# A change to a kernel

A Trainium2 kernel in Tile for eight cores. Each change is traced through the code before it is run; then its result is given, and at the end why.

## The inputs

From the reference program:

~~~python
kernel_name = 'mk_xattn_seq_d1_seqx_r4_6f484b'
~~~

The reference program's inputs, by name, type and shape, before any split over the cores:

~~~text
x: bfloat16 [16, 256, 256]
ctx_1024: bfloat16 [16, 256, 256]
L0_xattn_sa_wq: bfloat16 [256, 256]
L0_xattn_sa_bq: bfloat16 [256]
L0_xattn_sa_wk: bfloat16 [256, 256]
L0_xattn_sa_bk: bfloat16 [256]
L0_xattn_sa_wv: bfloat16 [256, 256]
L0_xattn_sa_bv: bfloat16 [256]
L0_xattn_sa_wo: bfloat16 [256, 256]
L0_xattn_sa_bo: bfloat16 [256]
L0_xattn_ca_wq: bfloat16 [256, 256]
L0_xattn_ca_bq: bfloat16 [256]
L0_xattn_ca_wk: bfloat16 [256, 256]
L0_xattn_ca_bk: bfloat16 [256]
L0_xattn_ca_wv: bfloat16 [256, 256]
L0_xattn_ca_bv: bfloat16 [256]
L0_xattn_ca_wo: bfloat16 [256, 256]
L0_xattn_ca_bo: bfloat16 [256]
L0_xattn_ln1_g: bfloat16 [256]
L0_xattn_ln1_b: bfloat16 [256]
L0_xattn_ln2_g: bfloat16 [256]
L0_xattn_ln2_b: bfloat16 [256]
L0_xattn_ln3_g: bfloat16 [256]
L0_xattn_ln3_b: bfloat16 [256]
L0_xattn_router_w: bfloat16 [256, 8]
L0_xattn_router_b: bfloat16 [8]
L0_xattn_e_w1: bfloat16 [8, 256, 1024]
L0_xattn_e_b1: bfloat16 [8, 1024]
L0_xattn_e_w2: bfloat16 [8, 1024, 256]
L0_xattn_e_b2: bfloat16 [8, 256]
~~~

## The kernel

This version passes the check below. Parts that the changes do not touch are left out, as marked.

~~~python
from concourse import bass, mybir
import concourse.tile as tile
from concourse.libnrt import PhysicalAddress, get_dma_mask_from_physical, logical_to_physical_core_id
from concourse.masks import make_identity
F32 = mybir.dt.float32
BF = mybir.dt.bfloat16
F16 = mybir.dt.float16
I32 = mybir.dt.int32
U32 = mybir.dt.uint32
ACT = mybir.ActivationFunctionType
ALU = mybir.AluOpType
AX = mybir.AxisListType
ET = mybir.EngineType
H, HD, D, FF, E = 16, 16, 256, 1024, 8
SHIFT = 20.0
REC_LO, REC_HI = 1e-30, 1e28
def input_shard_spec():
    c = ("core_a", "core_b", "hbm")
    return {"x": (c, None, None), "ctx_1024": (c, None, None)}
def kernel(tc, ins, outs):
    nc = tc.nc
    P = 128
    NT = 4
    T = NT * P
    NS = 2 * T
    out = outs[0]
    I = lambda n: ins["L0_xattn_" + n]
    import contextlib
    with contextlib.ExitStack() as st:
        cp = st.enter_context(tc.sbuf_pool(name="const", bufs=1))
        wk = st.enter_context(tc.sbuf_pool(name="work", bufs=2))
        aps = contextlib.ExitStack()
        pa = aps.enter_context(tc.psum_pool(name="psa", bufs=2))
        ident = cp.tile([P, P], BF, name="ident")
        make_identity(nc, ident[:])
        ones = cp.tile([P, P], BF, name="ones")
        nc.vector.memset(ones[:], 1.0)
        msk = cp.tile([P, 8], F32, name="msk")
        nc.vector.memset(msk[:], 1.0)
        nc.gpsimd.affine_select(out=msk[:], in_=msk[:], compare_op=ALU.is_ge, fill=0.0, base=0,
                                pattern=[[-HD, 8]], channel_multiplier=1)
        nc.gpsimd.affine_select(out=msk[:], in_=msk[:], compare_op=ALU.is_ge, fill=0.0, base=HD - 1,
                                pattern=[[HD, 8]], channel_multiplier=-1)
        mhalf = cp.tile([P, 2], F32, name="mhalf")
        nc.vector.memset(mhalf[:], -0.5)
        shiftc = cp.tile([P, 1], F32, name="shiftc")
        nc.vector.memset(shiftc[:], -SHIFT)
        e0 = cp.tile([P, P], BF, name="e0")
        nc.vector.memset(e0[:], 0.0)
        nc.vector.memset(e0[0:1, :], 1.0)
        def load_w(name, eng):
            t = cp.tile([P, 2, D], BF, name="w_" + name)
            eng.dma_start(out=t[:], in_=I(name).rearrange("(a p) f -> p a f", p=P))
            return t
        x_sb = cp.tile([P, NT, D], BF, name="in_x")
        c_sb = cp.tile([P, NT, D], BF, name="in_c")
        xv = ins["x"].rearrange("b (i p) d -> p b i d", p=P)
        cv = ins["ctx_1024"].rearrange("b (i p) d -> p b i d", p=P)
        W = {}
        bc = {}
        def load_bc(n, eng, width=D):
            t = cp.tile([P, width], BF, name="bc_" + n)
            eng.dma_start(out=t[:], in_=I(n)[:].partition_broadcast(P))
            bc[n] = t
        cols0 = cp.tile([4, P], BF, name="cols0")
        colsA = cp.tile([12, P], BF, name="colsA")
        colsB = cp.tile([64, P], BF, name="colsB")
        def load_col(t, j, n, eng):
            eng.dma_start(out=t[2 * j:2 * j + 2, :], in_=I(n).rearrange("(a p) -> a p", p=P))
        nc.sync.dma_start(out=x_sb[:, 0:2], in_=xv[:, 0])
        W["sa_wq"] = load_w("sa_wq", nc.scalar)
        nc.sync.dma_start(out=x_sb[:, 2:4], in_=xv[:, 1])
        W["sa_wk"] = load_w("sa_wk", nc.scalar)
        load_col(cols0, 0, "sa_bq", nc.sync)
        load_col(cols0, 1, "sa_bk", nc.sync)
        W["sa_wv"] = load_w("sa_wv", nc.sync)
        load_bc("sa_bv", nc.sync)
        nc.sync.dma_start(out=c_sb[:, 0:2], in_=cv[:, 0])
        nc.sync.dma_start(out=c_sb[:, 2:4], in_=cv[:, 1])
        for j, n in enumerate(["ca_bq", "ca_bk", "ln1_g", "ln1_b", "ln2_g", "ln2_b"]):
            load_col(colsA, j, n, nc.gpsimd if j % 2 else nc.sync)
        W["ca_wk"] = load_w("ca_wk", nc.sync)
        W["sa_wo"] = load_w("sa_wo", nc.sync)
        load_bc("sa_bo", nc.sync)
        W["ca_wv"] = load_w("ca_wv", nc.sync)
        load_bc("ca_bv", nc.sync)
        for n in ["ca_wq", "ca_wo"]:
            W[n] = load_w(n, nc.sync)
        for n in ["ca_bo", "ln3_g", "ln3_b"]:
            load_bc(n, nc.sync)
        load_bc("router_b", nc.sync, E)
        nc.sync.dma_start(out=colsB[:], in_=I("e_b1").rearrange("e (a p) -> (e a) p", p=P))
        rw = cp.tile([P, 2, E], BF, name="rw")
        nc.sync.dma_start(out=rw[:], in_=I("router_w").rearrange("(a p) e -> p a e", p=P))
        b2 = cp.tile([E, D], BF, name="b2")
        nc.sync.dma_start(out=b2[:], in_=I("e_b2")[:, :])
        w1 = [cp.tile([P, 2, FF], BF, name=f"w1_{e}") for e in range(E)]
        w2 = [cp.tile([P, 8, D], BF, name=f"w2_{e}") for e in range(E)]
        st.enter_context(tc.manual_schedule(engines={ET.PE, ET.Activation, ET.DVE, ET.Pool}))
        ident16 = cp.tile([P, P], F16, name="ident16")
        nc.gpsimd.tensor_copy(ident16[:], ident[:])
        tri = cp.tile([P, P], BF, name="tri")
        nc.gpsimd.affine_select(out=tri[:], in_=ones[:], compare_op=ALU.is_gt, fill=0.0,
                                base=0, pattern=[[1, P]], channel_multiplier=-1)
        iota_s = cp.tile([P, T], F16, name="iota_s")
        nc.gpsimd.iota(iota_s[:], pattern=[[1, T]], base=1, channel_multiplier=0,
                       allow_small_or_imprecise_dtypes=True)
        iota_e = cp.tile([P, E], F32, name="iota_e")
        nc.gpsimd.iota(iota_e[:], pattern=[[1, E]], base=0, channel_multiplier=0,
                       allow_small_or_imprecise_dtypes=True)
        sid = cp.tile([P, NS // P], F32, name="sid")
        nc.gpsimd.iota(sid[:], pattern=[[P, NS // P]], base=1, channel_multiplier=1,
                       allow_small_or_imprecise_dtypes=True)
        colS = cp.tile([P, 4], F32, name="colS")
        colA = cp.tile([P, 12], F32, name="colA")
        colB = cp.tile([P, 64], F32, name="colB")
        CB = {"sa_bq": 0, "sa_bk": 2, "ca_bq": 4, "ca_bk": 6, "ln1_g": 8, "ln1_b": 10, "ln2_g": 12, "ln2_b": 14}
        def col(n, g):
            k = CB[n] + g
            return colS[:, k:k + 1] if k < 4 else colA[:, k - 4:k - 3]
        def cols_T(src, n, dst):
            ps = pa.tile([P, n], BF, name="pcol", tag="M")
            nc.tensor.transpose(ps[:], src[:], ident[:n, :n])
            nc.vector.tensor_copy(dst[:], ps[:])
        def pair_T(src, dst, b, act=False):
            ps = pa.tile([P, 2, 2, P], BF, name="tp", tag="M")
            for i in range(2):
                for a in range(2):
                    nc.tensor.transpose(ps[:, a, i, :], src[:, 2 * b + i, a * P:(a + 1) * P], ident[:])
            o = dst[:, :, b * 256:(b + 1) * 256]
            i = ps[:].rearrange("p a i t -> p a (i t)")
            if act:
                nc.scalar.copy(o, i)
            else:
                nc.vector.tensor_copy(o, i)
        def proj_T(wt, srcT, g, tsl, dst, bias, act=False):
            n = tsl.stop - tsl.start
            ps = pa.tile([P, 512], F32, name="pj", tag="M")
            for a in range(2):
                nc.tensor.matmul(ps[:, :n], lhsT=wt[:, a, g * P:(g + 1) * P], rhs=srcT[:, a, tsl],
                                 start=(a == 0), stop=(a == 1))
            if act:
                nc.scalar.activation(dst, ps[:, :n], ACT.Identity, bias=bias)
            else:
                nc.vector.tensor_scalar(out=dst, in0=ps[:, :n], scalar1=bias, scalar2=None, op0=ALU.add)
        def proj_V(wt, srcT, V, bv, b):
            ps = pa.tile([P, 2, D], F32, name="pv", tag="M")
            for i in range(2):
                for a in range(2):
                    nc.tensor.matmul(ps[:, i, :], lhsT=srcT[:, a, (2 * b + i) * P:(2 * b + i + 1) * P],
                                     rhs=wt[:, a, :], start=(a == 0), stop=(a == 1))
            nc.vector.tensor_tensor(out=V[:, 2 * b:2 * b + 2, :, 0:HD],
                                    in0=ps[:].rearrange("p i (h e) -> p i h e", h=H),
                                    in1=bv[:].rearrange("p (h e) -> p h e", h=H).unsqueeze(1).to_broadcast(
                                        [P, 2, H, HD]), op=ALU.add)
        att = contextlib.ExitStack()
        ap_ = att.enter_context(tc.sbuf_pool(name="attn", bufs=1))
        xT = ap_.tile([P, 2, T], BF, name="xT")
        cT = ap_.tile([P, 2, T], BF, name="cT")
        Qs = ap_.tile([P, 2, T], BF, name="Qs")
        Qc = ap_.tile([P, 2, T], BF, name="Qc")
        Kb = [ap_.tile([P, 2, T], BF, name=f"Kb{k}") for k in range(2)]
        Ks = ap_.tile([P, H, T], BF, name="Ks")
        Kc32 = ap_.tile([P, H, T // 2], F32, name="Kc")
        Kc = Kc32[:].bitcast(BF)
        Vs = ap_.tile([P, NT, H, HD + 1], BF, name="Vs")
        Vc = ap_.tile([P, NT, H, HD + 1], BF, name="Vc")
        x1T = ap_.tile([P, 2, T], BF, name="x1T")
        recs = cp.tile([P, 2 * NT, H], F32, name="recs")
        x2 = cp.tile([P, NT, D], BF, name="x2")
        x2T = cp.tile([P, 2, T], BF, name="x2T")
        nc.gpsimd.memset(Vs[:, :, :, HD:HD + 1], 1.0)
        nc.gpsimd.memset(Vc[:, :, :, HD:HD + 1], 1.0)
        nc.gpsimd.memset(Kc32[:], 0.0)
        yst32 = [cp.tile([P, 2, T // 2], F32, name=f"yst{k}") for k in range(3)]
        yst = [t[:].bitcast(BF) for t in yst32]
        def mask_K(K, kb, h):
            nc.vector.tensor_scalar(out=K[:, h, :], in0=kb[:, h // 8, :], scalar1=msk[:, h % 8:h % 8 + 1],
                                    scalar2=None, op0=ALU.mult)
        def spread_K():
            v = Kc.rearrange("p (g j) t -> p j g t", j=8)
            for j in range(8):
                r = slice(HD * j, HD * j + HD)
                nc.sync.dma_start(out=v[r, j], in_=Kb[1][r, :, :])
            load_experts()
        def load_experts():
            for e in range(E):
                nc.sync.dma_start(out=w1[e][:], in_=I("e_w1")[e].rearrange("(a p) f -> p a f", p=P))
                nc.sync.dma_start(out=w2[e][:], in_=I("e_w2")[e].rearrange("(a p) d -> p a d", p=P))
        ORDER = (1, 3, 0, 2)
        class Post:
            def __init__(self, i, O, wo, bo, res, g, bb, dstT, tail):
                self.__dict__.update(i=i, O=O, wo=wo, bo=bo, res=res, g=g, bb=bb, dstT=dstT, tail=tail,
                                     ps=None, mv=None)
                rec = recs[:, ORDER.index(i) + (0 if wo is W["sa_wo"] else NT), :]
                nc.vector.reciprocal(rec, O[:, :, HD])
                self.on = wk.tile([P, D], BF, name="on")
                nc.vector.tensor_tensor(out=self.on[:].rearrange("p (h e) -> p h e", h=H), in0=O[:, :, 0:HD],
                                        in1=rec.unsqueeze(2).to_broadcast([P, H, HD]), op=ALU.mult)
            def tr(self):
                self.oT = wk.tile([P, 2, P], BF, name="oT")
                ps = pa.tile([P, 2, P], BF, name="tp", tag="S" if self.tail else "M")
                for a in range(2):
                    nc.tensor.transpose(ps[:, a, :], self.on[:, a * P:(a + 1) * P], ident[:])
                nc.vector.tensor_copy(self.oT[:], ps[:])
            def pre(self):
                if self.ps is None:
                    self.ps = pa.tile([P, D], F32, name="pw", tag="O" if self.tail else "M")[:]
                nc.tensor.matmul(self.ps, lhsT=e0[:], rhs=bc[self.bo][:], start=True, stop=False)
                self.res(self.ps, self.i)
            def wo_(self):
                self.pre()
                for a in range(2):
                    nc.tensor.matmul(self.ps, lhsT=self.oT[:, a, :], rhs=self.wo[:, a, :],
                                     start=False, stop=(a == 1))
                if self.mv is None:
                    self.mv = wk.tile([P, 2], F32, name="mv", tag="mvt" if self.tail else "mv")
                    self.rstd = wk.tile([P, 1], F32, name="rstd", tag="rst" if self.tail else "rstd")
                stats = wk.tile([P, 6], F32, name="stats")
                nc.vector.bn_stats(stats[:], self.ps)
                nc.vector.bn_aggr(self.mv[:], stats[:])
                nc.vector.tensor_scalar(out=self.rstd[:], in0=self.mv[:, 1:2], scalar1=1e-5, scalar2=None,
                                        op0=ALU.add)
                nc.gpsimd.tensor_tensor(out=self.rstd[:], in0=self.rstd[:], in1=mhalf[:, 0:1], op=ALU.pow)
            def z_(self):
                self.z = wk.tile([P, D], BF, name="z")
                nc.vector.tensor_scalar(out=self.z[:], in0=self.ps, scalar1=self.mv[:, 0:1],
                                        scalar2=self.rstd[:], op0=ALU.subtract, op1=ALU.mult)
            def trz(self):
                if self.tail:
                    pss = [pa.tile([P, P], BF, name="tz", tag="S")[:] for a in range(2)]
                else:
                    t = pa.tile([P, 2, P], BF, name="tz", tag="M")
                    pss = [t[:, a, :] for a in range(2)]
                for a in range(2):
                    nc.tensor.transpose(pss[a], self.z[:, a * P:(a + 1) * P], ident[:])
                for a in range(2):
                    o = self.dstT[:, a, self.i * P:(self.i + 1) * P]
                    if self.tail and a == 0:
                        nc.scalar.activation(o, pss[a], ACT.Identity, bias=col(self.bb, a), scale=col(self.g, a))
                    else:
                        nc.vector.tensor_scalar(out=o, in0=pss[a], scalar1=col(self.g, a), scalar2=col(self.bb, a),
                                                op0=ALU.mult, op1=ALU.add)
        def res_sa(ps, i):
            nc.tensor.matmul(ps, lhsT=ident[:], rhs=x_sb[:, i, :], start=False, stop=False)
        def res_ca(ps, i):
            for a in range(2):
                nc.tensor.matmul(ps[:, a * P:(a + 1) * P], lhsT=x1T[:, a, i * P:(i + 1) * P], rhs=ident[:],
                                 start=False, stop=False)
        def q_ca(i):
            ps = pa.tile([P, 2, P], F32, name="pq", tag="M")
            for g in range(2):
                for a in range(2):
                    nc.tensor.matmul(ps[:, g, :], lhsT=W["ca_wq"][:, a, g * P:(g + 1) * P],
                                     rhs=x1T[:, a, i * P:(i + 1) * P], start=(a == 0), stop=(a == 1))
            for g in range(2):
                nc.vector.tensor_scalar(out=Qc[:, g, i * P:(i + 1) * P], in0=ps[:, g, :],
                                        scalar1=col("ca_bq", g), scalar2=None, op0=ALU.add)
        def warm(n):
            ps = pa.tile([P, 512], F32, name="warm", tag="S")
            for _ in range(n):
                nc.tensor.matmul(ps[:], lhsT=ident[:], rhs=w1[0][:, 0, 0:512], start=True, stop=True)
        lg = cp.tile([P, NT, E], F32, name="lg")
        mx = cp.tile([P, NT, 8], F32, name="mx")
        ix = cp.tile([P, NT, 8], U32, name="ix")
        def logits(i):
            plg = pa.tile([P, E], F32, name="plg", tag="M")
            for a in range(2):
                nc.tensor.matmul(plg[:], lhsT=x2T[:, a, i * P:(i + 1) * P], rhs=rw[:, a, :],
                                 start=(a == 0), stop=(a == 1))
            nc.vector.tensor_tensor(out=lg[:, i], in0=plg[:], in1=bc["router_b"][:], op=ALU.add)
            nc.vector.max(mx[:, i, :], lg[:, i, :])
            nc.vector.max_index(ix[:, i, :], mx[:, i, :], lg[:, i, :])
        def x2_rows(i, act=False):
            ps = pa.tile([P, 2, P], BF, name="tx", tag="M")
            for a in range(2):
                nc.tensor.transpose(ps[:, a, :], x2T[:, a, i * P:(i + 1) * P], ident[:])
            src = ps[:].rearrange("p a d -> p (a d)")
            if act:
                nc.scalar.copy(x2[:, i, :], src)
            else:
                nc.vector.tensor_copy(x2[:, i, :], src)
        units = []
        for Q, K, V, causal in ((Qs, Ks, Vs, True), (Qc, Kc, Vc, False)):
            for i in ORDER:
                kts = (0,) if causal and i % 2 == 0 else (0, 1)
                nh = 8 // len(kts)
                for u in range(H // nh):
                    units.append((Q, K, V, causal, i, kts, range(u * nh, u * nh + nh)))
        NU = len(units)
        pt, Ot = {}, {}
        def scores(n):
            Q, K, V, causal, i, kts, heads = units[n]
            S = pa.tile([P, 1024], F32, name="S", tag="S")
            c = 0
            for h in heads:
                for kt in kts:
                    k0 = (i // 2) * 256 + kt * P
                    nc.tensor.matmul(S[:, c:c + P], lhsT=K[:, h, k0:k0 + P],
                                     rhs=Q[:, h // 8, i * P:(i + 1) * P],
                                     start=True, stop=True, skip_group_check=True)
                    c += P
            p = ap_.tile([P, len(heads), len(kts), P], BF, name="p", tag="p", bufs=4)
            pt[n] = p
            nc.scalar.activation(p[:].rearrange("p h k q -> p (h k q)"), S[:], ACT.Exp, bias=shiftc[:], scale=0.25)
        def causal_mask(n):
            Q, K, V, causal, i, kts, heads = units[n]
            if causal:
                pm = pt[n][:, :, len(kts) - 1, :]
                nc.gpsimd.affine_select(out=pm, in_=pm, compare_op=ALU.is_ge, fill=0.0, base=0,
                                        pattern=[[0, len(heads)], [1, P]], channel_multiplier=-1)
        def av(n):
            Q, K, V, causal, i, kts, heads = units[n]
            if heads[0] == 0:
                Ot[causal, i] = pa.tile([P, H * (HD + 1)], F32, name="o", tag="O")
            O = Ot[causal, i][:].rearrange("p (h e) -> p h e", h=H)
            p = pt.pop(n)
            for j, h in enumerate(heads):
                for kt in kts:
                    nc.tensor.matmul(O[:, h, :], lhsT=p[:, j, kt, :], rhs=V[:, 2 * (i // 2) + kt, h, :],
                                     start=(kt == 0), stop=(kt == kts[-1]))
            return O if heads[-1] == H - 1 else None
        def make_post(causal, i, O, tail=False):
            if causal:
                return Post(i, O, W["sa_wo"], "sa_bo", res_sa, "ln1_g", "ln1_b", x1T, tail)
            return Post(i, O, W["ca_wo"], "ca_bo", res_ca, "ln2_g", "ln2_b", x2T, tail)
        def mask_heads(lo, hi):
            for h in range(lo, hi):
                mask_K(Ks, Kb[0], h)
        full = slice(0, T)
        pair_T(x_sb, xT, 0)
        pair_T(x_sb, xT, 1, act=True)
        cols_T(cols0, 4, colS)
        proj_T(W["sa_wq"], xT, 0, full, Qs[:, 0, :], col("sa_bq", 0))
        proj_T(W["sa_wk"], xT, 0, full, Kb[0][:, 0, :], col("sa_bk", 0), act=True)
        mask_heads(0, 4)
        proj_T(W["sa_wq"], xT, 1, full, Qs[:, 1, :], col("sa_bq", 1), act=True)
        scores(0)
        mask_heads(4, 8)
        proj_T(W["sa_wk"], xT, 1, full, Kb[0][:, 1, :], col("sa_bk", 1), act=True)
        scores(1)
        mask_heads(8, 12)
        proj_V(W["sa_wv"], xT, Vs, bc["sa_bv"], 0)
        todo = {n: [] for n in range(NU + 8)}
        def at(n, f, *args, **kw):
            todo[n].append(lambda: f(*args, **kw))
        at(0, mask_heads, 12, 16)
        at(0, cols_T, colsA, 12, colA)
        at(1, proj_V, W["sa_wv"], xT, Vs, bc["sa_bv"], 1)
        at(2, pair_T, c_sb, cT, 0)
        at(2, pair_T, c_sb, cT, 1)
        at(3, proj_T, W["ca_wk"], cT, 0, full, Kb[1][:, 0, :], col("ca_bk", 0))
        at(3, proj_T, W["ca_wk"], cT, 1, full, Kb[1][:, 1, :], col("ca_bk", 1))
        at(3, spread_K)
        at(9, proj_V, W["ca_wv"], cT, Vc, bc["ca_bv"], 0)
        at(11, proj_V, W["ca_wv"], cT, Vc, bc["ca_bv"], 1)
        for k in range(3):
            at(13 + k, nc.gpsimd.memset, yst32[k][:], 0.0)
        at(20, cols_T, colsB, 64, colB)
        def schedule_post(n, causal, i, O):
            post = make_post(causal, i, O)
            steps = (1, 2, 3, 4, 5) if causal and i % 2 else (2, 3, 5, 6, 7) if causal else (1, 2, 3, 4, 5)
            at(n + steps[0], post.tr)
            at(n + steps[1], post.wo_)
            at(n + steps[2], post.z_)
            at(n + steps[3], post.trz)
            if causal:
                at(n + steps[4], q_ca, i)
            else:
                at(n + steps[4], logits, i)
                at(n + steps[4], x2_rows, i)
        def run_units():
            for n in range(NU):
                if n + 2 < NU:
                    scores(n + 2)
                causal_mask(n)
                if n >= 1:
                    O = av(n - 1)
                    if O is not None:
                        schedule_post(n, units[n - 1][3], units[n - 1][4], O)
                for f in todo[n]:
                    f()
        ixf = cp.tile([P, 2, NT], F32, name="ixf")
        M12 = cp.tile([P, 2, NT, E], BF, name="M12")
        C12 = cp.tile([P, 2, NT, E], BF, name="C12")
        M = cp.tile([P, NT, E], BF, name="M")
        C = cp.tile([P, NT, E], BF, name="C")
        ex = cp.tile([P, NT, 8], F32, name="ex")
        toti = cp.tile([1, 2, E], I32, name="toti")
        sme = cp.tile([P, NT], F32, name="sme")
        dp = cp.tile([P, NT], F32, name="dp")
        p1 = cp.tile([P, NT, E], F32, name="p1")
        tot = cp.tile([P, E], F32, name="tot")
        ie_b = iota_e[:].unsqueeze(1).unsqueeze(1).to_broadcast([P, 2, NT, E])
        ix_b = ixf[:].unsqueeze(3).to_broadcast([P, 2, NT, E])
        def routing():
            nc.vector.tensor_copy(ixf[:], ix[:, :, 0:2].rearrange("p i k -> p k i"))
            nc.vector.tensor_tensor(out=M12[:], in0=ie_b, in1=ix_b, op=ALU.is_equal)
            nc.vector.tensor_tensor(out=M[:], in0=M12[:, 0], in1=M12[:, 1], op=ALU.add)
            nc.gpsimd.tensor_tensor(out=ex[:], in0=mx[:], in1=mx[:, :, 0:1].to_broadcast([P, NT, 8]),
                                    op=ALU.subtract)
            nc.scalar.activation(ex[:], ex[:], ACT.Exp)
            ptot = pa.tile([P, 2, E], F32, name="ptot", tag="M")
            for i in range(NT):
                nc.tensor.matmul(ptot[:, 0, :], lhsT=ones[:], rhs=M[:, i], start=(i == 0), stop=(i == NT - 1))
            ppos = pa.tile([P, NT, E], F32, name="ppos", tag="M")
            for i in range(NT):
                for j in range(i + 1):
                    nc.tensor.matmul(ppos[:, i, :], lhsT=(tri if j == i else ones)[:], rhs=M[:, j, :],
                                     start=(j == 0), stop=(j == i))
            nc.vector.tensor_tensor(out=C12[:], in0=ie_b, in1=ix_b, op=ALU.is_gt)
            nc.vector.tensor_scalar(out=toti[:, 0, :], in0=ptot[0:1, 0, :], scalar1=1.0, scalar2=float(T),
                                    op0=ALU.max, op1=ALU.min)
# ... lines 414 to 416 left out
            nc.vector.scalar_tensor_tensor(out=p1[:], in0=ppos[:], scalar=1.0, in1=M[:],
                                           op0=ALU.add, op1=ALU.mult)
            nc.vector.reciprocal(sme[:], sme[:])
            nc.vector.tensor_tensor(out=dp[:], in0=dp[:], in1=sme[:], op=ALU.mult)
            nc.scalar.activation(dp[:], dp[:], ACT.Exp)
            poff = pa.tile([P, E], F32, name="poff", tag="M")
            for i in range(NT):
                nc.tensor.matmul(poff[:], lhsT=ones[:], rhs=C[:, i], start=(i == 0), stop=(i == NT - 1))
            return poff
        def routing_end(poff):
            nc.vector.tensor_copy(tot[:], poff[:])
            nc.vector.tensor_scalar(out=toti[:, 1, :], in0=poff[0:1, :], scalar1=0.0, scalar2=float(NS),
                                    op0=ALU.max, op1=ALU.min)
            nc.vector.tensor_scalar(out=toti[:, 1, E - 1:E], in0=poff[0:1, E - 1:E], scalar1=float(NS - T),
                                    scalar2=float(NS), op0=ALU.max, op1=ALU.min)
        okt = cp.tile([P, 2 * NT * H], BF, name="okt")
        ok1 = cp.tile([P, 2 * NT * H], BF, name="ok1")
        bad = cp.tile([1, 1], I32, name="bad")
        low = cp.tile([1, 1], F32, name="low")
        def guard(lo, hi):
            r = recs[:, lo:hi, :].rearrange("p i h -> p (i h)")
            o = okt[:, lo * H:hi * H]
            nc.gpsimd.tensor_scalar(out=ok1[:, lo * H:hi * H], in0=r, scalar1=REC_LO, scalar2=None, op0=ALU.is_ge)
            nc.gpsimd.tensor_scalar(out=o, in0=r, scalar1=REC_HI, scalar2=None, op0=ALU.is_le)
            nc.gpsimd.tensor_tensor(out=o, in0=o, in1=ok1[:, lo * H:hi * H], op=ALU.mult)
        def guard_mm():
            pg = pa.tile([1, 2 * NT * H], F32, name="pg", tag="S")
            nc.tensor.matmul(pg[:], lhsT=ones[:, 0:1], rhs=okt[:], start=True, stop=True)
            return pg
        def guard_flag(pg):
            nc.vector.tensor_reduce(out=low[:], in_=pg[:], axis=AX.X, op=ALU.min)
            nc.vector.tensor_scalar(out=bad[:], in0=low[:], scalar1=P - 0.5, scalar2=None, op0=ALU.is_lt)
        def exact():
            cmask = ex_.tile([P, 3 * P], F32, name="cmask")
# ... lines 451 to 453 left out
            for Q, K, V, wo, bo, g_, b_, dstT, causal in (
                    (Qs, Ks[:], Vs, W["sa_wo"], "sa_bo", "ln1_g", "ln1_b", x1T, True),
                    (Qc, Kc, Vc, W["ca_wo"], "ca_bo", "ln2_g", "ln2_b", x2T, False)):
                with tc.For_i(0, NT, 1) as k:
# ... lines 458 to 460 left out
                    qt = ex_.tile([P, 2, P], BF, name="qt")
                    nc.vector.tensor_copy(qt[:], Q[:, :, bass.ds(q0, P)])
                    on = ex_.tile([P, D], BF, name="on_x")
                    with tc.For_i(0, 8, 1) as j:
                        kj = ex_.tile([P, 2, 2 * P], BF, name="kj")
                        kv = K.rearrange("p (g r) t -> p g (r t)", g=2)
                        nc.vector.tensor_copy(kj[:], kv[:, :, bass.ds(j * T + b * (2 * P), 2 * P)])
                        vj = ex_.tile([P, 2, 2, HD + 1], BF, name="vj")
# ... lines 469 to 473 left out
                        S = pa.tile([P, 2, 2 * P], F32, name="Sx", tag="S")
                        for g in range(2):
                            nc.tensor.matmul(S[:, g, :], lhsT=qt[:, g, :], rhs=kj[:, g, :], start=True, stop=True)
                        sc = ex_.tile([P, 2, 2 * P], F32, name="sc")
# ... lines 478 to 482 left out
                        top = ex_.tile([P, 2], F32, name="top")
# ... lines 484 to 486 left out
                        pb = ex_.tile([P, 2, 2 * P], BF, name="pb")
                        nc.scalar.activation(pb[:], sc[:], ACT.Exp)
                        pT_ = pa.tile([P, 2, 2, P], BF, name="pT", tag="M")
# ... lines 490 to 492 left out
                        pT = ex_.tile([P, 2, 2, P], BF, name="pTs")
                        nc.vector.tensor_copy(pT[:], pT_[:])
                        O = pa.tile([P, 2, HD + 1], F32, name="ox", tag="M")
# ... lines 496 to 499 left out
                        rec = ex_.tile([P, 2], F32, name="rec_x")
# ... lines 501 to 504 left out
                    oT = ex_.tile([P, 2, P], BF, name="oT_x")
                    tp = pa.tile([P, 2, P], BF, name="tp_x", tag="M")
# ... lines 507 to 509 left out
                    ps = pa.tile([P, D], F32, name="pw_x", tag="M")
                    nc.tensor.matmul(ps[:], lhsT=e0[:], rhs=bc[bo][:], start=True, stop=False)
                    if causal:
                        xr = ex_.tile([P, D], BF, name="xr")
                        nc.vector.tensor_copy(xr[:], x_sb[:].rearrange("p i d -> p (i d)")[:, bass.ds(i * D, D)])
                        nc.tensor.matmul(ps[:], lhsT=ident[:], rhs=xr[:], start=False, stop=False)
                    else:
                        x1 = ex_.tile([P, 2, P], BF, name="x1")
# ... lines 518 to 523 left out
                    stats = ex_.tile([P, 6], F32, name="stats_x")
                    mv = ex_.tile([P, 2], F32, name="mv_x")
                    rstd = ex_.tile([P, 1], F32, name="rstd_x")
# ... lines 527 to 530 left out
                    z = ex_.tile([P, D], BF, name="z_x")
                    nc.vector.tensor_scalar(out=z[:], in0=ps[:], scalar1=mv[:, 0:1], scalar2=rstd[:],
                                            op0=ALU.subtract, op1=ALU.mult)
                    tz = pa.tile([P, 2, P], BF, name="tz_x", tag="M")
                    for a in range(2):
                        nc.tensor.transpose(tz[:, a, :], z[:, a * P:(a + 1) * P], ident[:])
                    y = ex_.tile([P, 2, P], BF, name="y_x")
# ... lines 538 to 541 left out
                    if causal:
                        pq = pa.tile([P, 2, P], F32, name="pq_x", tag="M")
                        qn = ex_.tile([P, 2, P], BF, name="qn")
# ... lines 545 to 551 left out
                    else:
                        plg = pa.tile([P, E], F32, name="plg_x", tag="M")
# ... lines 554 to 556 left out
                        lgx = ex_.tile([P, E], F32, name="lgx")
                        mxx = ex_.tile([P, 8], F32, name="mxx")
                        ixx = ex_.tile([P, 8], U32, name="ixx")
# ... lines 560 to 564 left out
                        px = pa.tile([P, 2, P], BF, name="px_x", tag="M")
# ... lines 566 to 575 left out
        O = av(NU - 1)
# ... lines 577 to 600 left out
        att.close()
        rt = st.enter_context(tc.sbuf_pool(name="route", bufs=1, reuse_waits="tile"))
        def regs(eng, row):
            _, vals = nc.values_load_multi_w_load_instructions(
                toti[0:1, row, :], engines=[eng], min_val=0 if row else 1, max_val=NS if row else T,
                skip_runtime_bounds_check_because=why)
            return vals
# ... lines 608 to 611 left out
        def shape_regs(e):
            r = nc.tensor.shape_register(e)
            nc.tensor.move_shape([r], [[(1, cnt_pe[e])]])
            a = nc.scalar.shape_register(e)
            nc.scalar.move_shape([a], [[(1, cnt_act[e])]])
            v = nc.vector.shape_register(e)
            nc.vector.move_shape([v], [[(1, cnt_dve[e])]])
            shp[e] = (r, a, v)
        NST = NS // P
        yT = rt.tile([P, 2, NS + T], BF, name="yT")
        sel, pd, xg, hT, py = {}, {}, {}, {}, {}
        def open_pp():
            aps.close()
            return st.enter_context(tc.psum_pool(name="psm", bufs=2, reuse_waits="tile"))
        def make_sel(e):
            v = shp[e][2]
            sel[e] = wk.tile([P, NT, T], BF, name="sel", tag="sel", bufs=2)
            for i in range(NT):
                nc.vector.tensor_scalar(out=sel[e][:, i, :].shape_from_register(v),
                                        in0=iota_s[:].shape_from_register(v),
                                        scalar1=p1[:, i, e:e + 1], scalar2=None, op0=ALU.is_equal)
        def disp_mm(e, a, i):
            r = shp[e][0]
            if i == 0:
                pd[e, a] = pp.tile([P, 512], F32, name=f"pd{a}", tag=f"D{a}", bufs=1)
            nc.tensor.matmul(pd[e, a][:].shape_from_register(r), lhsT=x2[:, i, a * P:(a + 1) * P],
                             rhs=sel[e][:, i, :].shape_from_register(r), start=(i == 0), stop=(i == NT - 1))
        def disp_cp(e, a):
            v = shp[e][2]
            xg[e, a] = wk.tile([P, T], BF, name=f"xg{a}", tag=f"xg{a}", bufs=2)
            nc.vector.tensor_copy(xg[e, a][:].shape_from_register(v), pd[e, a][:].shape_from_register(v))
        def l1(e, ft):
            r, a_, _ = shp[e]
            if ft == 0:
                hT[e] = wk.tile([P, 8, T], BF, name="hT", tag="hT", bufs=2)
            ps = pp.tile([P, 512], F32, name="ph", tag="M", bufs=4)
            for a in range(2):
                nc.tensor.matmul(ps[:, :].shape_from_register(r), lhsT=w1[e][:, a, ft * P:(ft + 1) * P],
                                 rhs=xg[e, a][:].shape_from_register(r), start=(a == 0), stop=(a == 1))
            nc.scalar.activation(hT[e][:, ft, :].shape_from_register(a_), ps[:, :].shape_from_register(a_),
                                 ACT.Gelu, bias=colB[:, e * 8 + ft:e * 8 + ft + 1])
        def l2(e, ft):
            r = shp[e][0]
            if ft == 0:
                py[e] = pp.tile([P, 2, 512], F32, name="py", tag="S", bufs=1)
            for a in range(2):
                nc.tensor.matmul(py[e][:, a, :].shape_from_register(r), lhsT=w2[e][:, ft, a * P:(a + 1) * P],
                                 rhs=hT[e][:, ft, :].shape_from_register(r), start=(ft == 0), stop=(ft == 7))
        def y_out(e):
            a_ = shp[e][1]
            for a in range(2):
                nc.scalar.activation(yst[e % 3][:, a, :].shape_from_register(a_),
                                     py[e][:, a, :].shape_from_register(a_), ACT.Copy)
        def y_place(e):
            nc.vector.tensor_copy(yT[:, :, bass.ds(off_last if e == E - 1 else off_dve[e], T)], yst[e % 3])
        Comb = rt.tile([P, NST, T], BF, name="Comb")
        def comb_parts(s, eng):
            c0 = wk.tile([P, 2, T], BF, name="c0", tag="c0" if eng is nc.vector else "c1")
            yield eng.tensor_scalar(out=c0[:], in0=srow[:], scalar1=sid[:, s:s + 1], scalar2=None, op0=ALU.is_equal)
            yield eng.tensor_tensor(out=c0[:], in0=c0[:], in1=wrow[:], op=ALU.mult)
            yield eng.tensor_tensor(out=Comb[:, s, :], in0=c0[:, 0], in1=c0[:, 1], op=ALU.add)
        def row(src, idn, dst, k):
            ps = pp.tile([P, 512], F32, name="prow", tag="M", bufs=4)
            for i in range(NT):
                nc.tensor.matmul(ps[:, i * P:(i + 1) * P], lhsT=src[:, k, i:i + 1].to_broadcast([P, P]),
                                 rhs=idn[:], start=True, stop=True)
            nc.vector.tensor_copy(dst[:, k, :], ps[:])
# ... lines 679 to 692 left out
        wts = rt.tile([P, 2, NT], F32, name="wts")
        wd2 = rt.tile([P, 2, NT, E], F32, name="wd2")
        wd = rt.tile([P, NT, E], BF, name="wd")
        sm = rt.tile([P, 2, NT, E], F32, name="sm")
        slot = rt.tile([P, 2, NT], F32, name="slot")
        wts16 = rt.tile([P, 2, NT], BF, name="wts16")
        slot16 = rt.tile([P, 2, NT], F16, name="slot16")
        srow = rt.tile([P, 2, T], F16, name="srow")
        wrow = rt.tile([P, 2, T], BF, name="wrow")
        wdT = rt.tile([E, NT, P], BF, name="wdT")
        p2 = rt.tile([P, NT, E], F32, name="p2")
        def prep():
            nc.vector.tensor_scalar(out=wts[:, 0], in0=dp[:], scalar1=1.0, scalar2=None, op0=ALU.add)
            nc.vector.reciprocal(wts[:, 0], wts[:, 0])
            nc.vector.tensor_tensor(out=wts[:, 1], in0=dp[:], in1=wts[:, 0], op=ALU.mult)
            nc.vector.tensor_copy(wts16[:], wts[:])
            nc.gpsimd.tensor_tensor(out=p2[:], in0=p1[:], in1=tot[:].unsqueeze(1).to_broadcast([P, NT, E]),
                                    op=ALU.add)
            nc.gpsimd.tensor_tensor(out=sm[:], in0=M12[:], in1=p2[:].unsqueeze(1).to_broadcast([P, 2, NT, E]),
                                    op=ALU.mult)
            nc.gpsimd.tensor_tensor(out=wd2[:], in0=M12[:], in1=wts[:].unsqueeze(3).to_broadcast([P, 2, NT, E]),
                                    op=ALU.mult)
            nc.gpsimd.tensor_tensor(out=wd[:], in0=wd2[:, 0], in1=wd2[:, 1], op=ALU.add)
        def prep2():
            nc.vector.tensor_reduce(out=slot[:], in_=sm[:], axis=AX.X, op=ALU.add)
            nc.vector.tensor_copy(slot16[:], slot[:])
        def prep_wd():
            pwt = pp.tile([E, NT, P], BF, name="pwt", tag="M", bufs=4)
            for i in range(NT):
                nc.tensor.transpose(pwt[:, i, :], wd[:, i, :], ident[:])
            nc.vector.tensor_copy(wdT[:], pwt[:])
        ysb = rt.tile([P, NST, D], BF, name="ysb")
        pc = {}
        def y_rows(s):
            ps = pp.tile([P, 2, P], BF, name="pyt", tag=f"D{s % 2}", bufs=1)
            for a in range(2):
                nc.tensor.transpose(ps[:, a, :], yT[:, a, s * P:(s + 1) * P], ident[:])
            psv = ps[:].rearrange("p a d -> p (a d)")
            if s % 2:
                nc.vector.tensor_copy(ysb[:, s, :], psv)
            else:
                nc.scalar.copy(ysb[:, s, :], psv)
        def combine_head(i):
            pc[i] = pp.tile([P, 512], F32, name="pc", tag="M", bufs=4)[:, :D]
            nc.tensor.matmul(pc[i], lhsT=ident[:], rhs=x2[:, i, :], start=True, stop=False)
            nc.tensor.matmul(pc[i], lhsT=wdT[:, i, :], rhs=b2[:], start=False, stop=False)
        def combine(i, tiles):
            for s in tiles:
                nc.tensor.matmul(pc[i], lhsT=Comb[:, s, i * P:(i + 1) * P], rhs=ysb[:, s, :],
                                 start=False, stop=(s == NST - 1))
# ... lines 743 to 794 left out
        mine = [rt.tile([P, D], BF, name=f"mine{i}") for i in range(NT)]
        every = [rt.tile([P, 8, D], BF, name=f"every{i}") for i in range(NT)]
# ... lines 797 to 800 left out
                def phys(r):
                    return logical_to_physical_core_id(arm.logical - rank + r, arm.node_id_4, trn_type="TRN2")
# ... lines 803 to 813 left out
        with tc.collective(replica_groups=[list(range(8))], shared_outs=[t[:] for t in every], sems=NT) as cc:
            mv3, rs3, tmp3 = {}, {}, {}
            for i in range(NT + 1):
                k = i - 1
                if i < NT:
                    ps = pc[i]
                    combine(i, range(half, NST))
                    st3 = wk.tile([P, 6], F32, name="st3")
                    nc.vector.bn_stats(st3[:], ps)
                    mv3[i] = wk.tile([P, 2], F32, name="mv3")
                    rs3[i] = wk.tile([P, 1], F32, name="rs3")
                    tmp3[i] = wk.tile([P, D], F32, name="tmp3")
# ... lines 826 to 838 left out
~~~

## The check

Each version is built for the chip and then run in the instruction-level simulator with its race detector on. The run must end, and the outputs must be finite and agree with the reference within bounds. A version can fail by a data race, a semaphore race, a deadlock, NaN or inf, wrong values, a read of memory that it has not written, or a refusal by the build. The simulator fills memory that was never written with NaN and refuses most reads of bytes that still belong to an earlier tile. Tile gives a tile its slot at its first write; tiles of one tag take their slots in the order in which the code first writes them, while other ready work may be reordered; a deadlock over slots is found when the kernel is built.

## Change 1, to the kernel above

~~~diff
--- before.py
+++ after.py
@@ -68,17 +68,17 @@
         def load_col(t, j, n, eng):
             eng.dma_start(out=t[2 * j:2 * j + 2, :], in_=I(n).rearrange("(a p) -> a p", p=P))
         nc.sync.dma_start(out=x_sb[:, 0:2], in_=xv[:, 0])
-        W["sa_wq"] = load_w("sa_wq", nc.scalar)
-        nc.sync.dma_start(out=x_sb[:, 2:4], in_=xv[:, 1])
         W["sa_wk"] = load_w("sa_wk", nc.scalar)
-        load_col(cols0, 0, "sa_bq", nc.sync)
-        load_col(cols0, 1, "sa_bk", nc.sync)
+        W["sa_wq"] = load_w("sa_wq", nc.sync)
+        nc.scalar.dma_start(out=x_sb[:, 2:4], in_=xv[:, 1])
+        load_col(cols0, 0, "sa_bq", nc.gpsimd)
+        load_col(cols0, 1, "sa_bk", nc.gpsimd)
         W["sa_wv"] = load_w("sa_wv", nc.sync)
         load_bc("sa_bv", nc.sync)
         nc.sync.dma_start(out=c_sb[:, 0:2], in_=cv[:, 0])
         nc.sync.dma_start(out=c_sb[:, 2:4], in_=cv[:, 1])
         for j, n in enumerate(["ca_bq", "ca_bk", "ln1_g", "ln1_b", "ln2_g", "ln2_b"]):
-            load_col(colsA, j, n, nc.gpsimd if j % 2 else nc.sync)
+            load_col(colsA, j, n, nc.sync)
         W["ca_wk"] = load_w("ca_wk", nc.sync)
         W["sa_wo"] = load_w("sa_wo", nc.sync)
         load_bc("sa_bo", nc.sync)
@@ -98,19 +98,25 @@
         w2 = [cp.tile([P, 8, D], BF, name=f"w2_{e}") for e in range(E)]
         st.enter_context(tc.manual_schedule(engines={ET.PE, ET.Activation, ET.DVE, ET.Pool}))
         ident16 = cp.tile([P, P], F16, name="ident16")
-        nc.gpsimd.tensor_copy(ident16[:], ident[:])
         tri = cp.tile([P, P], BF, name="tri")
-        nc.gpsimd.affine_select(out=tri[:], in_=ones[:], compare_op=ALU.is_gt, fill=0.0,
-                                base=0, pattern=[[1, P]], channel_multiplier=-1)
         iota_s = cp.tile([P, T], F16, name="iota_s")
-        nc.gpsimd.iota(iota_s[:], pattern=[[1, T]], base=1, channel_multiplier=0,
-                       allow_small_or_imprecise_dtypes=True)
         iota_e = cp.tile([P, E], F32, name="iota_e")
-        nc.gpsimd.iota(iota_e[:], pattern=[[1, E]], base=0, channel_multiplier=0,
-                       allow_small_or_imprecise_dtypes=True)
         sid = cp.tile([P, NS // P], F32, name="sid")
-        nc.gpsimd.iota(sid[:], pattern=[[P, NS // P]], base=1, channel_multiplier=1,
-                       allow_small_or_imprecise_dtypes=True)
+        def late_consts():
+            nc.gpsimd.tensor_copy(ident16[:], ident[:])
+            nc.gpsimd.affine_select(out=tri[:], in_=ones[:], compare_op=ALU.is_gt, fill=0.0,
+                                    base=0, pattern=[[1, P]], channel_multiplier=-1)
+            nc.gpsimd.iota(iota_s[:], pattern=[[1, T]], base=1, channel_multiplier=0,
+                           allow_small_or_imprecise_dtypes=True)
+            nc.gpsimd.iota(iota_e[:], pattern=[[1, E]], base=0, channel_multiplier=0,
+                           allow_small_or_imprecise_dtypes=True)
+            nc.gpsimd.iota(sid[:], pattern=[[P, NS // P]], base=1, channel_multiplier=1,
+                           allow_small_or_imprecise_dtypes=True)
+            nc.gpsimd.memset(Vc[:, :, :, HD:HD + 1], 1.0)
+        cneg = cp.tile([P, 4, P], BF, name="cneg")
+        nc.vector.memset(cneg[:], 0.0)
+        nc.gpsimd.affine_select(out=cneg[:], in_=cneg[:], compare_op=ALU.is_ge, fill=-1.0e30, base=0,
+                                pattern=[[0, 4], [1, P]], channel_multiplier=-1)
         colS = cp.tile([P, 4], F32, name="colS")
         colA = cp.tile([P, 12], F32, name="colA")
         colB = cp.tile([P, 64], F32, name="colB")
@@ -170,13 +176,17 @@
         x2 = cp.tile([P, NT, D], BF, name="x2")
         x2T = cp.tile([P, 2, T], BF, name="x2T")
         nc.gpsimd.memset(Vs[:, :, :, HD:HD + 1], 1.0)
-        nc.gpsimd.memset(Vc[:, :, :, HD:HD + 1], 1.0)
         nc.gpsimd.memset(Kc32[:], 0.0)
         yst32 = [cp.tile([P, 2, T // 2], F32, name=f"yst{k}") for k in range(3)]
         yst = [t[:].bitcast(BF) for t in yst32]
-        def mask_K(K, kb, h):
-            nc.vector.tensor_scalar(out=K[:, h, :], in0=kb[:, h // 8, :], scalar1=msk[:, h % 8:h % 8 + 1],
-                                    scalar2=None, op0=ALU.mult)
+        def mask_heads(b, heads, eng):
+            c = slice(b * 256, b * 256 + 256)
+            for h in heads:
+                o, i, m = Ks[:, h, c], Kb[0][:, h // 8, c], msk[:, h % 8:h % 8 + 1]
+                if eng is nc.vector:
+                    eng.tensor_scalar(out=o, in0=i, scalar1=m, scalar2=None, op0=ALU.mult)
+                else:
+                    eng.tensor_tensor(out=o, in0=i, in1=m.to_broadcast([P, 256]), op=ALU.mult)
         def spread_K():
             v = Kc.rearrange("p (g j) t -> p j g t", j=8)
             for j in range(8):
@@ -187,7 +197,7 @@
             for e in range(E):
                 nc.sync.dma_start(out=w1[e][:], in_=I("e_w1")[e].rearrange("(a p) f -> p a f", p=P))
                 nc.sync.dma_start(out=w2[e][:], in_=I("e_w2")[e].rearrange("(a p) d -> p a d", p=P))
-        ORDER = (1, 3, 0, 2)
+        ORDER = (1, 0, 3, 2)
         class Post:
             def __init__(self, i, O, wo, bo, res, g, bb, dstT, tail):
                 self.__dict__.update(i=i, O=O, wo=wo, bo=bo, res=res, g=g, bb=bb, dstT=dstT, tail=tail,
@@ -280,6 +290,7 @@
                 nc.scalar.copy(x2[:, i, :], src)
             else:
                 nc.vector.tensor_copy(x2[:, i, :], src)
+        PE_MASK = (1, 0, 2)
         units = []
         for Q, K, V, causal in ((Qs, Ks, Vs, True), (Qc, Kc, Vc, False)):
             for i in ORDER:
@@ -292,21 +303,26 @@
         def scores(n):
             Q, K, V, causal, i, kts, heads = units[n]
             S = pa.tile([P, 1024], F32, name="S", tag="S")
-            c = 0
-            for h in heads:
-                for kt in kts:
+            w = len(heads) * P
+            by_pe = causal and i in PE_MASK
+            if by_pe:
+                for c in range((len(kts) - 1) * w, len(kts) * w, 512):
+                    nc.tensor.matmul(S[:, c:c + 512], lhsT=ident[:], rhs=cneg[:].rearrange("p a q -> p (a q)"),
+                                     start=True, stop=False, skip_group_check=True)
+            for kt in kts:
+                for j, h in enumerate(heads):
                     k0 = (i // 2) * 256 + kt * P
+                    c = kt * w + j * P
                     nc.tensor.matmul(S[:, c:c + P], lhsT=K[:, h, k0:k0 + P],
                                      rhs=Q[:, h // 8, i * P:(i + 1) * P],
-                                     start=True, stop=True, skip_group_check=True)
-                    c += P
-            p = ap_.tile([P, len(heads), len(kts), P], BF, name="p", tag="p", bufs=4)
+                                     start=not (by_pe and kt == kts[-1]), stop=True, skip_group_check=True)
+            p = ap_.tile([P, len(kts), len(heads), P], BF, name="p", tag="p", bufs=4)
             pt[n] = p
-            nc.scalar.activation(p[:].rearrange("p h k q -> p (h k q)"), S[:], ACT.Exp, bias=shiftc[:], scale=0.25)
+            nc.scalar.activation(p[:].rearrange("p k h q -> p (k h q)"), S[:], ACT.Exp, bias=shiftc[:], scale=0.25)
         def causal_mask(n):
             Q, K, V, causal, i, kts, heads = units[n]
-            if causal:
-                pm = pt[n][:, :, len(kts) - 1, :]
+            if causal and i not in PE_MASK:
+                pm = pt[n][:, len(kts) - 1]
                 nc.gpsimd.affine_select(out=pm, in_=pm, compare_op=ALU.is_ge, fill=0.0, base=0,
                                         pattern=[[0, len(heads)], [1, P]], channel_multiplier=-1)
         def av(n):
@@ -317,49 +333,58 @@
             p = pt.pop(n)
             for j, h in enumerate(heads):
                 for kt in kts:
-                    nc.tensor.matmul(O[:, h, :], lhsT=p[:, j, kt, :], rhs=V[:, 2 * (i // 2) + kt, h, :],
+                    nc.tensor.matmul(O[:, h, :], lhsT=p[:, kt, j, :], rhs=V[:, 2 * (i // 2) + kt, h, :],
                                      start=(kt == 0), stop=(kt == kts[-1]))
             return O if heads[-1] == H - 1 else None
         def make_post(causal, i, O, tail=False):
             if causal:
                 return Post(i, O, W["sa_wo"], "sa_bo", res_sa, "ln1_g", "ln1_b", x1T, tail)
             return Post(i, O, W["ca_wo"], "ca_bo", res_ca, "ln2_g", "ln2_b", x2T, tail)
-        def mask_heads(lo, hi):
-            for h in range(lo, hi):
-                mask_K(Ks, Kb[0], h)
         full = slice(0, T)
+        b0, b1 = slice(0, 256), slice(256, 512)
+        pw0 = pa.tile([P, P], F32, name="pw0", tag="O")
+        for _ in range(20):
+            nc.tensor.matmul(pw0[:], lhsT=ones[:], rhs=ones[:], start=True, stop=True)
         pair_T(x_sb, xT, 0)
+        cols_T(cols0, 4, colS)
+        proj_T(W["sa_wk"], xT, 0, b0, Kb[0][:, 0, b0], col("sa_bk", 0), act=True)
+        proj_T(W["sa_wq"], xT, 0, b0, Qs[:, 0, b0], col("sa_bq", 0))
+        mask_heads(0, range(0, 4), nc.vector)
+        proj_T(W["sa_wk"], xT, 1, b0, Kb[0][:, 1, b0], col("sa_bk", 1), act=True)
         pair_T(x_sb, xT, 1, act=True)
-        cols_T(cols0, 4, colS)
-        proj_T(W["sa_wq"], xT, 0, full, Qs[:, 0, :], col("sa_bq", 0))
-        proj_T(W["sa_wk"], xT, 0, full, Kb[0][:, 0, :], col("sa_bk", 0), act=True)
-        mask_heads(0, 4)
-        proj_T(W["sa_wq"], xT, 1, full, Qs[:, 1, :], col("sa_bq", 1), act=True)
         scores(0)
-        mask_heads(4, 8)
-        proj_T(W["sa_wk"], xT, 1, full, Kb[0][:, 1, :], col("sa_bk", 1), act=True)
+        mask_heads(0, range(4, 8), nc.vector)
+        proj_T(W["sa_wq"], xT, 1, b0, Qs[:, 1, b0], col("sa_bq", 1))
+        proj_T(W["sa_wk"], xT, 0, b1, Kb[0][:, 0, b1], col("sa_bk", 0), act=True)
         scores(1)
-        mask_heads(8, 12)
+        proj_T(W["sa_wk"], xT, 1, b1, Kb[0][:, 1, b1], col("sa_bk", 1), act=True)
+        mask_heads(0, range(8, 12), nc.vector)
+        mask_heads(1, range(4, 8), nc.gpsimd)
         proj_V(W["sa_wv"], xT, Vs, bc["sa_bv"], 0)
         todo = {n: [] for n in range(NU + 8)}
         def at(n, f, *args, **kw):
             todo[n].append(lambda: f(*args, **kw))
-        at(0, mask_heads, 12, 16)
-        at(0, cols_T, colsA, 12, colA)
-        at(1, proj_V, W["sa_wv"], xT, Vs, bc["sa_bv"], 1)
+        at(0, mask_heads, 0, range(12, 16), nc.vector)
+        at(0, mask_heads, 1, range(8, 16), nc.gpsimd)
+        at(0, late_consts)
+        at(1, proj_T, W["sa_wq"], xT, 0, b1, Qs[:, 0, b1], col("sa_bq", 0))
+        at(1, mask_heads, 1, range(0, 4), nc.vector)
+        at(1, cols_T, colsA, 12, colA)
+        at(2, proj_T, W["sa_wq"], xT, 1, b1, Qs[:, 1, b1], col("sa_bq", 1))
         at(2, pair_T, c_sb, cT, 0)
-        at(2, pair_T, c_sb, cT, 1)
-        at(3, proj_T, W["ca_wk"], cT, 0, full, Kb[1][:, 0, :], col("ca_bk", 0))
-        at(3, proj_T, W["ca_wk"], cT, 1, full, Kb[1][:, 1, :], col("ca_bk", 1))
-        at(3, spread_K)
-        at(9, proj_V, W["ca_wv"], cT, Vc, bc["ca_bv"], 0)
-        at(11, proj_V, W["ca_wv"], cT, Vc, bc["ca_bv"], 1)
+        at(3, pair_T, c_sb, cT, 1)
+        at(4, proj_V, W["sa_wv"], xT, Vs, bc["sa_bv"], 1)
+        at(4, proj_T, W["ca_wk"], cT, 0, full, Kb[1][:, 0, :], col("ca_bk", 0))
+        at(5, proj_T, W["ca_wk"], cT, 1, full, Kb[1][:, 1, :], col("ca_bk", 1))
+        at(5, spread_K)
+        at(8, proj_V, W["ca_wv"], cT, Vc, bc["ca_bv"], 0)
+        at(13, proj_V, W["ca_wv"], cT, Vc, bc["ca_bv"], 1)
         for k in range(3):
             at(13 + k, nc.gpsimd.memset, yst32[k][:], 0.0)
         at(20, cols_T, colsB, 64, colB)
         def schedule_post(n, causal, i, O):
             post = make_post(causal, i, O)
-            steps = (1, 2, 3, 4, 5) if causal and i % 2 else (2, 3, 5, 6, 7) if causal else (1, 2, 3, 4, 5)
+            steps = (1, 2, 4, 5, 6) if i != ORDER[2] or causal else (1, 2, 3, 4, 5)
             at(n + steps[0], post.tr)
             at(n + steps[1], post.wo_)
             at(n + steps[2], post.z_)
~~~

### Trace

1. The hunks, in order.
 - Load hunk: queues move for `sa_wq`, `sa_wk`, the second half of `x_sb`, `cols0` and `colsA`. Destinations are unchanged.
 - Constants hunk: `ident16`, `tri`, the iotas and the ones column of `Vc` move into `late_consts()`. New `cneg` [128, 4, 128] BF.
 - Mask hunk: `mask_heads(b, heads, eng)` masks 256 columns of `Ks`, on DVE or Pool.
 - `ORDER` becomes (1, 0, 3, 2), and `PE_MASK = (1, 0, 2)` is added.
 - `scores`, `causal_mask`, `av`: `p` is laid out [kt, head, q]. The causal mask for i in PE_MASK is a matmul of `cneg` into `S`.
 - Prologue and `at` table: `pw0` (tag "O"), half-width projections, a new schedule.
 - `schedule_post`: new `steps`.

2. Loads. Each destination tile keeps the same bytes and source; only the issuing engine or the place in the order changes. Tile generates the waits from the tile accesses, so `pair_T(x_sb, xT, 0)` still waits for `x_sb[:, 0:2]`. Closed.

3. `late_consts` is called from `at(0, late_consts)`. Is anything it writes read earlier? `tri` is read in `routing`, `iota_s` in `make_sel`, `sid` in `comb_parts`, all after the units. `ie_b` only forms a view of `iota_e`. `Vc` is read by cross-attention `av`, first in iteration 13. `Vc` is assigned before the call happens. Closed for the printed lines.

4. `cneg`. The DVE memset fills all of it, then Pool keeps 0 where q - p >= 0 and fills -1.0e30 elsewhere. With p the key and q the query, that is the causal diagonal. It adds 1 KiB per partition. After scale 0.25 and bias -20 the exponential of a masked entry is 0, finite. Closed.

5. PE mask in PSUM. `S` is [128, 1024] F32, two 2 KiB banks. For i=1, w = 4*128 = 512 and kts = (0, 1): the mask loop gives c = 512 only, one whole bank, `start=True`. The kt=0 matmuls go to columns 0..511 with `start=True`; the kt=1 matmuls go to 512..1023 with `start=False`, so they add. For i=0 and i=2, w = 1024 and kts = (0,): c = 0 and 512, and all eight heads add. The Trainium skill says the first-matmul flag clears bits over the whole bank; no `start=True` matmul reaches a masked bank after its `cneg` matmul. For i=3 the Pool select on `pt[n][:, 1]` remains. `av` indexes `p[:, kt, j, :]`, matching the layout. Closed.

6. Banks: "M" 2×1, "S" 2×2, "O" 2×1 make 8. `pw0` takes one "O" slot, and nothing reads it after its 20 matmuls, so it is released. It reads `ones`, written by a DVE memset. Closed.

7. Units under the new ORDER. Causal: i=1 gives units 0-3, i=0 gives 4-5, i=3 gives 6-9, i=2 gives 10-11. Cross: i=1 12-15, i=0 16-19, i=3 20-23, i=2 24-27. NU = 28. `scores(n + 2)` opens iteration n, `av(n - 1)` follows, and `todo[n]` runs last.

8. Self-attention operands.
 - `scores(0)` and `scores(1)` use heads 0-7 of block 0, masked in the prologue, and `Qs[:, 0, b0]`.
 - `scores(2)`, iteration 0, uses heads 8-11, masked in the prologue, and `Qs[:, 1, b0]`, also written there.
 - `scores(3)`, iteration 1, uses heads 12-15, masked in `todo[0]`.
 - `scores(6)`, iteration 4, needs block 1 heads 0-3 (`todo[1]`) and `Qs[:, 0, b1]` (`todo[1]`).
 - `scores(8)`, iteration 6, needs heads 8-11 of block 1 (`todo[0]`) and `Qs[:, 1, b1]` (`todo[2]`).
 - `av(6)`, iteration 7, needs `Vs` block 1, from `todo[4]`.
 All written first.

9. Cross-attention keys and values. `cT` is complete after `todo[3]`; `Kb[1]` is written in `todo[4]` and `todo[5]`; `spread_K` is in `todo[5]`; `scores(12)` reads `Kc` in iteration 10. `Vc` block 0 is from `todo[8]`, first read by `av(12)` in iteration 13; block 1 is from `todo[13]`, first read by `av(20)` in iteration 21. Closed.

10. Cross-attention queries: who writes `Qc` before `scores(12)`? The only writer in the unit path is `q_ca(i)`, queued by `at(n + steps[4], q_ca, i)`. For i=1, unit 3 ends the heads, so `av(3)` returns O in iteration 4 and `schedule_post` is called with n = 4. The new line `steps = (1, 2, 4, 5, 6) if i != ORDER[2] or causal else (1, 2, 3, 4, 5)` takes the first tuple for every causal unit. `q_ca(1)` lands in `todo[4 + 6] = todo[10]`.
 Iteration 10 begins with `scores(12)`: Q = `Qc`, i = 1, `rhs=Q[:, h // 8, 128:256]` for heads 0-3. `todo[10]` comes after it. So the matmuls of `scores(12)` precede in program order the DVE write of `Qc[:, g, 128:256]`. Before the change the odd tuple (1, 2, 3, 4, 5) put it in `todo[9]`, one iteration ahead.

11. Does something else fill `Qc`? No memset names `Qc`; the other `q_ca` calls write other columns, later still. `exact()` runs on its own path and reads `Qc` too. Could the scheduler move the write ahead? `manual_schedule` covers PE and DVE, and dependencies follow trace order, so the write is a later access to bytes already read. Nothing closes this: `scores(12)` reads a tile that has had no write at all, and so has no slot by then.

12. The other queries: `q_ca(0)` is n=6, `todo[12]`, against `scores(16)` in iteration 14; `q_ca(3)` is n=10, `todo[16]`, against `scores(20)` in 18; `q_ca(2)` is n=12, `todo[18]`, against `scores(24)` in 22. Those hold. Only i=1 misses, by one place in iteration 10.

13. Tag "M" over the longer gap between `wo_` and `z_`: post 1 holds a slot from iteration 6 to 8, and `tp` and `pv` use the other, each evacuated by DVE earlier in order. With slots drawn from a free pool this does not block.

14. Weighing. The single fault is the read of `Qc[:, 0, 128:256]` by `scores(12)` before any write. It holds on every schedule, since it is program order. It should be met as a read of never-written memory, before any NaN could reach an output. The forecast is failure by G.

Verdict before the run: it reads memory that it has not written, or goes out of bounds (chance of passing: 3 in 100).

### Result

The version read memory that it had not written, or went out of bounds.

~~~text
concourse.bass_interp.WorkerFailure: Worker process crashed during simulation: 1 (exit code 1), 2 (exit code 1), 3 (exit code 1), 4 (exit code 1), 5 (exit code 1), 6 (exit code 1), 7 (exit code 1), 8 (exit code 1)
Worker 1 raised RuntimeError: Attempt to read data for sbuf tensor Qc_210 (id: 62) accessed memory that's uninitialized
(The other workers' errors are in this exception's `raised`, and on stderr.)
~~~

## Trying a fix

Step 10 found this fault: the message's `Qc_210` is the tile `Qc`, whose columns 128 to 255 `scores(12)` reads in iteration 10 ahead of `q_ca(1)` in `todo[10]`. The `steps` line is at fault; the first causal post needs its query projection in `todo[9]`.

~~~diff
--- before.py
+++ after.py
@@ -385,5 +385,5 @@
         def schedule_post(n, causal, i, O):
             post = make_post(causal, i, O)
-            steps = (1, 2, 4, 5, 6) if i != ORDER[2] or causal else (1, 2, 3, 4, 5)
+            steps = (1, 2, 3, 4, 5) if i == ORDER[0 if causal else 2] else (1, 2, 4, 5, 6)
             at(n + steps[0], post.tr)
             at(n + steps[1], post.wo_)
~~~

The causal post of i=1 now runs in iterations 5 to 9, so `q_ca(1)` writes both halves of `Qc` before `scores(12)`. All other posts keep their steps. Its "M" slot is freed by `z_` in iteration 7, before the next post takes one in 8, so slot pressure falls. What remains is a second fault behind the first, in the masks, the left-out tail or the numerics; the printed order shows none. Chance of passing: 91 in 100.

The patched version passed the check.

The run confirms that the patched version passes; it was not run on a chip. The patch cures the fault and gives up the longer `wo_` to `z_` gap for the first causal post. Steps `(1, 2, 4, 5, 5)` would likely keep it, untested. The forecast's "before the next post takes one in 8" is wrong: that post's `tr` takes an "M" tile in iteration 7, queued after `z_`. No run tested any hunk alone.

## Why change 1 failed

A producer has to stand ahead of its first consumer in program order. In `run_units`, iteration n issues `scores(n + 2)` first and `todo[n]` last, so the query projection for i=1 must be in `todo[9]` or earlier. The old tuple `(1, 2, 3, 4, 5)` for odd causal i put it in `todo[9]`, the last list that runs before `scores(12)`, so one more step was already too late. On a chip the matmul would take whatever bytes lay in that SBUF, and heads 0 to 3 of i=1 would attend with wrong queries (not run).

The trace in hindsight. The trace's forecast was right, and step 10 decided it. Step 12's margins recount correctly: 12 against 14, 16 against 18, 18 against 22. Step 1 slips on one load: the queue of `sa_wk` does not move, since it is issued from `nc.scalar` before and after, and only its place in the order changes; nothing in the verdict rests on that. Step 11's words on slots ("has no slot by then") go beyond the message, which says only that the bytes were uninitialized. Step 13 rested partly on a guess about tag "M" ("With slots drawn from a free pool this does not block"). The failing version itself built and reached the simulator, and the patched version keeps the `(1, 2, 4, 5, 6)` gap for five of the seven posts that `schedule_post` places, which supports it. The pass also settles the doubts on `late_consts`, the PE mask and the new mask schedule together, as far as the check and its inputs reach.

To carry over. When a software-pipelined schedule table or unit order changes, compute for each producer the iteration it lands in and compare it with the iteration that issues its first consumer, including which comes first inside one iteration.
